# A change to a kernel

A Trainium2 kernel in raw Bass. Each change is traced through the code before it is run; then its result is given, and at the end why.

## The inputs

From the reference program:

~~~python
kernel_name = 'mk_recurrent_d1_jaxref_r4_9406a7'
_drawn_inputs = setup_inputs
def setup_inputs(seed: int=0):
    np.random.seed(seed)
    _w = jnp.asarray
    def _L0_attn_setup():
        import jax, jax.numpy as jnp
        import numpy as np
        import math
        EMBED_DIM = 256
        NUM_HEADS = 16
        HEAD_DIM = EMBED_DIM // NUM_HEADS
        key = jax.random.key(seed)
        ks = jax.random.split(key, 5)
        B, S, D = (2, 512, EMBED_DIM)
        s = 1.0 / math.sqrt(D)
        x = jax.random.normal(ks[0], (B, S, D), dtype=jnp.float32)
        W_qkv = jax.random.normal(ks[1], (3 * D, D), dtype=jnp.float32) * s
        b_qkv = jax.random.normal(ks[2], (3 * D,), dtype=jnp.float32) * 0.01
        W_out = jax.random.normal(ks[3], (D, D), dtype=jnp.float32) * s
        b_out = jax.random.normal(ks[4], (D,), dtype=jnp.float32) * 0.01
        return {'x': x, 'W_qkv': W_qkv, 'b_qkv': b_qkv, 'W_out': W_out, 'b_out': b_out}
    _L0_attn_in = _L0_attn_setup()
    def _L0_ffn_setup():
        import jax, jax.numpy as jnp
        import numpy as np
        B, S, H = (2, 1024, 256)
        I = 128
        E = 8
        TOPK = 2
        NGROUP = 2
        TOPK_GROUP = 1
        ROUTED_SCALE = 1.0
        def _silu(x):
            return x * jax.nn.sigmoid(x)
        key = jax.random.key(seed)
        ks = jax.random.split(key, 9)
        def w(k, shape, s=0.05):
            return jax.random.normal(k, shape, dtype=jnp.float32) * s
        return {'hidden_states': jax.random.normal(ks[0], (B, S, H), dtype=jnp.float32), 'router_weight': w(ks[1], (E, H)), 'correction_bias': w(ks[2], (E,)), 'w_gate': w(ks[3], (E, H, I)), 'w_up': w(ks[4], (E, H, I)), 'w_down': w(ks[5], (E, I, H)), 'sw_gate': w(ks[6], (H, I)), 'sw_up': w(ks[7], (H, I)), 'sw_down': w(ks[8], (I, H))}
    _L0_ffn_in = _L0_ffn_setup()
    _d = {'L0_attn_x': _L0_attn_in['x'], 'L0_attn_W_qkv': _L0_attn_in['W_qkv'], 'L0_attn_b_qkv': _L0_attn_in['b_qkv'], 'L0_attn_W_out': _L0_attn_in['W_out'], 'L0_attn_b_out': _L0_attn_in['b_out'], 'L0_ffn_router_weight': _L0_ffn_in['router_weight'], 'L0_ffn_correction_bias': _L0_ffn_in['correction_bias'], 'L0_ffn_w_gate': _L0_ffn_in['w_gate'], 'L0_ffn_w_up': _L0_ffn_in['w_up'], 'L0_ffn_w_down': _L0_ffn_in['w_down'], 'L0_ffn_sw_gate': _L0_ffn_in['sw_gate'], 'L0_ffn_sw_up': _L0_ffn_in['sw_up'], 'L0_ffn_sw_down': _L0_ffn_in['sw_down']}
    _x0 = _d['L0_attn_x']
    _d['L0_attn_x'] = jax.random.normal(jax.random.fold_in(jax.random.key(seed), 1), (4, 2048, 256), dtype=_x0.dtype)
    del _x0
    return _d
def setup_inputs(seed=0):
    import zlib
    import numpy as np
    out = dict(_drawn_inputs(seed))
    spreads = {}
    factors = {'L0_attn_b_qkv': 35.608,
     'L0_attn_b_out': 44.359,
     'L0_ffn_correction_bias': 14.972,
     'L0_ffn_router_weight': 3.602}
    for name, (base, spread) in spreads.items():
        noise = np.random.default_rng([zlib.crc32(name.encode()), seed]).standard_normal(out[name].shape)
        drawn = base * np.exp(spread * noise) if base else spread * noise
        out[name] = jnp.asarray(drawn.astype(out[name].dtype))
    for name, factor in factors.items():
        out[name] = (out[name] * factor).astype(out[name].dtype)
    return out
~~~

## The kernel

This version passes the check below. Parts that the changes do not touch are left out, as marked.

~~~python
import collections
import itertools
from contextlib import ExitStack
import numpy as np
import concourse.bass as bass
from concourse import mybir
ALU = mybir.AluOpType
ACT = mybir.ActivationFunctionType
AX = mybir.AxisListType
RMAX = bass.bass_isa.ReduceOp.max
F32 = mybir.dt.float32
BF16 = mybir.dt.bfloat16
# ... lines 13 to 15 left out
P = 128
B, S, D = 4, 2048, 256
H, HD = 16, 16
E, I = 8, 128
NE = E + 1
# ... lines 21 to 23 left out
NBLK = B * S // TB
BPB = S // TB
# ... lines 26 to 36 left out
RING = 3
SLOTS = 3
STACKS = 3
TILE_IN = 256
TILES_IN = 2 * B * S // TILE_IN + E
SLOTS_IN = TILES_IN * TILE_IN
WGU = 2 * DC * I
WROW = WGU + D
GROUP = 4
ROUTE_FROM, SIDE_FROM, NORMS_AT = 8, 8, 5
PREFIX_TURNS, LIST_TURN, LISTED_AFTER, TILES_AFTER = (31, 36), 61, 136, 16
# ... lines 48 to 58 left out
VW = 32
# ... lines 60 to 65 left out
SCORE = QS * QS * HD ** 0.5
# ... lines 67 to 69 left out
SHIFT_AT_Q, SHIFT_AT_K = 2.0 ** 8, 2.0 ** 12
# ... lines 71 to 128 left out
        before = [(i, k * P - min(lo, i * P + P) + 1) for i in reversed(range(k)) if i * P < lo]
# ... lines 130 to 158 left out
def plan():
    chunks, steps, at = [], [], {}
    for n in range(BH):
        limited = head_of(n) < LIMITED
        for kts in steps_of(n):
# ... lines 164 to 170 left out
            mine, base = [], 0
# ... lines 172 to 183 left out
def ring_slots():
    cold = [t for t in range(2 * TILES) if t % 2 != t % TILES // KT]
    for first in cold[4:]:
        for second in cold:
            if second < first + KT:
                continue
            order, slots = list(range(RING)), []
# ... lines 191 to 197 left out
def constants():
# ... lines 199 to 215 left out
    low = (np.arange(E)[None, :] < np.arange(E)[:, None]).astype(np.float32)
# ... lines 217 to 285 left out
def tokens_stage(nc, a, keep):
    gate_all = keep["gate_all"]
    with ExitStack() as ctx:
# ... lines 289 to 291 left out
        w_qkv = r.sb("w_qkv", [P, 2, DC, 3 * D], F16)
        w_r = r.sb("w_r", [P, 2, DC, E], F16)
        w_gu = r.sb("w_gu", [P, 2, DC, 2, NE, I], F16)
# ... lines 295 to 298 left out
        raw_gu = flat[:, at_gu:at_qkv].rearrange("p (c w e i) -> p c w e i", w=2, c=DC, e=NE)
        raw_qkv = flat[:, at_qkv:at_r].rearrange("p (c n) -> p c n", c=DC)
        raw_r = flat[:, at_r:at_r + DC * E].rearrange("p (c n) -> p c n", c=DC)
# ... lines 302 to 307 left out
        scale = r.sb("scale", [P, 4])
# ... lines 309 to 318 left out
        xT = r.sb("xT", [P, 2, 2, DC, TB], F16)
# ... lines 320 to 330 left out
        hid = spare_x[:, TB // 2:TB // 2 + TB]
# ... lines 332 to 339 left out
        PRODUCTS = [(c, w, x) for c in range(DC) for w, x in ((0, 0), (0, 1), (1, 0))]
# ... lines 341 to 361 left out
        w_high = r.sem("w_high")
        w_low = r.sem("w_low")
# ... lines 364 to 388 left out
        first_loads = [(ident[:], a["ident"]), (raw_qkv, wT), (raw_r, a["wT_router"].rearrange("(c p) n -> p c n", p=P))]
        for n, sw in enumerate(("sw_gate", "sw_up")):
            first_loads.append((raw_gu[:, :, n, E, :], a[sw].rearrange("(c p) i -> p c i", p=P)))
        PIECES = [(c, n) for c in range(DC) for n in range(2)]
        expert_loads = [(raw_gu[:, c, n, 0:E, :], a[("w_gate", "w_up")[n]][:, c * P:(c + 1) * P, :].rearrange("e p i -> p e i"))
                        for c, n in PIECES]
# ... lines 395 to 406 left out
        with nc.Block() as block:
            @block.sync
            def _(sp):
                def load_x(j):
                    sp.dma_start(x_raw[:, j % 3], block_rows(x_rows, j)).then_inc(x_in[j % 3], 16)
                def store_parts(j, ks):
                    b, g = divmod(j, BPB)
                    cols = slice(g * TB, (g + 1) * TB)
                    for k in ks:
                        m = ORDER[k]
                        first = b * H + 8 * (m % DC)
                        dst = (q_stack if m < DC else k_stack)[first:first + 8, :, cols]
                        sp.wait_ge(part1, 4 * j + k + 1)
                        sp.wait_ge(part2, 4 * j + k + 1)
                        for n, part in enumerate((0, 0, 1) if m < DC else (0, 1, 0)):
                            sp.dma_start(dst[:, n * HD + 1:(n + 1) * HD + 1, :], parts[:, k, part, :]).then_inc(parts_out[k], 16)
                def store_rest(j):
                    b, g = divmod(j, BPB)
                    cols = slice(g * TB, (g + 1) * TB)
                    sp.wait_ge(v_out, j + 1)
                    sp.dma_start(v_rows[j], v_block[:].rearrange("p h t d -> p (h t d)")).then_inc(v_stored, 16)
# ... lines 428 to 435 stand in the diff
                                 w_gu.bitcast(F32)[:, :, :, :, e, :].rearrange("p w c n i -> p (w c n) i")).then_inc(w_stored, 16)
                    sp.dma_start(row[:, WGU:WROW], w_d[:, e, :]).then_inc(w_stored, 16)
                def store_xn(j):
                    sp.wait_ge(xn_ready, j + 1)
                    sp.dma_start(block_rows(keep["xn"], j), x[:, j % 2]).then_inc(xn_stored[j % 2], 16)
# ... lines 441 to 457 left out
                    for group, sem in ((first_loads, raw_in), (loads, loaded)):
                        for dst, src in group:
                            sp.dma_start(dst, src).then_inc(sem, 16)
                load_x(1)
# ... lines 462 to 475 stand in the diff
                    store_parts(j, (2, 3))
                    store_rest(j)
                    if j == 1:
                        for k in range(3):
# ... lines 480 to 492 left out
            def _(pe):
# ... lines 494 to 501 left out
                def chunks(j, ms):
                    for m in ms:
                        for k, (c, w, x) in enumerate(PRODUCTS):
                            mm = pe.matmul(GU[:, m, :], w_qkv[:, w, c, m * P:(m + 1) * P], xT[:, j % 2, x, c, :],
                                           start=(k == 0), stop=(k == len(PRODUCTS) - 1))
                        mm.then_inc(qk_mm, 1)
                def k_chunks(j):
# ... lines 509 to 514 left out
                    chunks(j, ORDER[:2])
                def q_chunks(j):
                    if j > 0:
                        pe.wait_ge(hid_ready, j)
                    chunks(j, ORDER[2:])
                def values(j):
                    if j > 0:
                        pe.wait_ge(y_out, j)
                    for t in range(TT):
                        for k, (c, w, x) in enumerate(PRODUCTS):
                            mm = pe.matmul(VY[:, t // 2, (t % 2) * D:(t % 2 + 1) * D], xT[:, j % 2, x, c, t * P:(t + 1) * P],
                                           w_qkv[:, w, c, 2 * D:3 * D], start=(k == 0), stop=(k == len(PRODUCTS) - 1))
                    mm.then_inc(v_mm, 1)
                def router(j):
                    pe.wait_ge(qk_out, 4 * j + 2)
                    for t in range(TT):
                        for k, (c, w, x) in enumerate(PRODUCTS):
                            mm = pe.matmul(GU[:, 3, t * E:(t + 1) * E], xT[:, j % 2, x, c, t * P:(t + 1) * P],
                                           w_r[:, w, c, :], start=(k == 0), stop=(k == len(PRODUCTS) - 1))
                    mm.then_inc(logit_mm, 1)
                def gate_up(j):
                    if j + 1 < NBLK:
                        pe.wait_ge(qk_out, 4 * j + 4)
                    for n in range(2):
                        for k, (c, w, x) in enumerate(PRODUCTS):
                            mm = pe.matmul(shared_at(j)[:, n, :], w_gu[:, w, c, n, E, :], xT[:, j % 2, x, c, :],
                                           start=(k == 0), stop=(k == len(PRODUCTS) - 1))
                    mm.then_inc(gu_mm, 1)
                def own(j):
                    pe.wait_ge(squared, 2 * (j + 1))
                    pe.wait_ge(own_ready, DC * (j + 1))
                    for c in range(DC):
                        for n in range(3):
                            mm = pe.matmul(GU[n * VW:(n + 1) * VW, 2, :], head_sum[:, c, :], squares[:, n * DC + c, :],
                                           start=(c == 0), stop=(c == DC - 1))
                    mm.then_inc(own_mm, 1)
                def down(j):
                    pe.wait_ge(hid_ready, j + 1)
                    pe.wait_ge(v_out, j + 1)
                    for t in range(TT):
# ... lines 555 to 576 stand in the diff
                        gate_up(j)
                        k_chunks(j + 1)
                    down(j)
            @block.gpsimd
            def _(pool):
# ... lines 582 to 585 left out
                for j in range(NBLK):
# ... lines 587 to 589 left out
                    for k, m in enumerate(ORDER):
                        pool.wait_ge(part1, 4 * j + k + 1)
                        nc.gpsimd.tensor_tensor(parts[:, k, 1, :], qk[:, m, :], parts[:, k, 0, :],
                                                ALU.subtract).then_inc(part2, 1)
            @block.scalar
            def _(act):
                def high(n, dst, src):
                    nc.scalar.activation(dst, src, ACT.Copy, scale=scale[:, n:n + 1]).then_inc(w_high, 1)
                def size(dst, src):
                    nc.scalar.activation(dst, src, ACT.Abs).then_inc(sized, 1)
                def size_experts(k):
                    c, n = PIECES[k]
                    act.wait_ge(raw_e_in, 16 * len(PIECES))
                    if k > 0:
                        act.wait_ge(peaked_e_part, k)
                    nc.scalar.activation(size_e, raw_gu[:, c, n, 0:E, :].rearrange("p e i -> p (e i)"), ACT.Abs).then_inc(sized_e, 1)
                def high_experts(k):
                    c, n = PIECES[k]
                    act.wait_ge(scaled, 2)
                    high(3, w_gu[:, 0, c, n, 0:E, :], raw_gu[:, c, n, 0:E, :])
                def root(j):
                    act.wait_ge(var_ready, j + 1)
                    nc.scalar.activation(std[:], var[:], ACT.Sqrt).then_inc(std_ready, 1)
# ... lines 613 to 623 left out
                def take_logits(j):
                    act.wait_ge(logit_mm, j + 1)
                    nc.scalar.activation(logits[:, j * TT:(j + 1) * TT, :].rearrange("p t e -> p (t e)"), GU[:, 3, 0:TT * E],
                                         ACT.Copy, scale=undo[:, 1:2]).then_inc(logit_out, 1)
                def take_xT(j):
                    act.wait_ge(turned, j + 1)
                    if j > 1:
                        act.wait_ge(gu_mm, j - 1)
                    for c in range(DC):
                        nc.scalar.activation(xT[:, j % 2, 0, c, :], T[:, c, :], ACT.Copy, scale=XS).then_inc(xT_high, 1)
                def gated(j):
# ... lines 635 to 637 left out
                    nc.scalar.activation(hid[:], shared_at(j)[:, 0, :], ACT.Silu, scale=undo[:, 2:3]).then_inc(silu, 1)
                def take_v(j):
# ... lines 640 to 642 left out
                    for u in range(2):
                        ins = nc.scalar.activation(v_block[:, :, 2 * u:2 * u + 2, :], VY[:, u, :].rearrange("p (t h d) -> p h t d", t=2, d=HD),
                                                   ACT.Copy, scale=undo[:, 0:1])
                    ins.then_inc(v_out, 1)
                def shift_of(j):
# ... lines 648 to 650 left out
                    nc.scalar.activation(shift[HALF:HALF + H, :], GU[HALF:HALF + H, 2, :], ACT.Identity, bias=lift[HALF:HALF + H, :],
                                         scale=SHIFT_AT_Q / SCORE).then_inc(shift_ready, 1)
# ... lines 653 to 656 left out
                    nc.scalar.copy(gate_all[:, j * TT:(j + 1) * TT, :].rearrange("p t d -> p (t d)"),
                                   VY[:].rearrange("p a n -> p (a n)")).then_inc(y_out, 1)
                act.wait_ge(marks_set, 1)
                root(0)
                act.wait_ge(raw_in, 16 * len(first_loads))
# ... lines 662 to 676 stand in the diff
                    square(j, DC)
                    if j > 0:
                        keep_shared(j - 1)
                    split(j, 2)
                    square(j, 0)
# ... lines 682 to 686 left out
                    if j + 1 < NBLK:
                        take_xT(j + 1)
                    shift_of(j)
                    if SIZE_AT <= j < SIZE_AT + len(PIECES):
                        size_experts(j - SIZE_AT)
                    for k in range(len(PIECES)):
# ... lines 693 to 700 left out
            def _(dve):
# ... lines 702 to 708 left out
                def scales(lo, hi, n):
# ... lines 710 to 712 left out
                    once(v.tensor_scalar(top.bitcast(I32), top.bitcast(I32), mask, None, ALU.bitwise_and))
                    v.tensor_scalar(undo[:, lo:hi], top, 2.0 ** -14 / XS, None, ALU.mult)
                    once(v.reciprocal(scale[:, lo:hi], top))
                    last = v.tensor_scalar(scale[:, lo:hi], scale[:, lo:hi], 2.0 ** 14, None, ALU.mult)
                    if n == 0:
# ... lines 718 to 726 stand in the diff
                    v.tensor_reduce(peak[:, 4 + k:5 + k], size_e, AX.X, ALU.max).then_inc(peaked_e_part, 1)
                    if k == len(PIECES) - 1:
                        dve.wait_ge(peaked_e_part, k + 1)
# ... lines 730 to 736 stand in the diff
                    ln.begin(j)
                    dve.wait_ge(x_in[j % 3], 16 * (j // 3 + 1))
                    for t in range(TT):
                        last = v.bn_stats(stats[:, t, :], x_raw[:, j % 3, t, :])
                    ln(last)
                    v.memset(idle[:], 0.0)
                    for t in range(TT):
                        last = v.bn_aggr(mv[:, t, :], stats[:, t, :])
                    ln(last)
                    v.tensor_scalar(var[:], mv[:, :, 1], 1e-5, None, ALU.add).then_inc(var_ready, 1)
                def ln_apply(j):
                    dve.wait_ge(std_ready, j + 1)
                    if j > 1:
                        dve.wait_ge(turned, j - 1)
                        dve.wait_ge(xn_stored[j % 2], 16 * (j // 2))
                    ln(v.reciprocal(rstd[:], std[:]))
                    for t in range(TT):
                        ins = v.tensor_scalar(x[:, j % 2, t, :], x_raw[:, j % 3, t, :], mv[:, t, 0:1], rstd[:, t:t + 1], ALU.subtract, ALU.mult)
                    ins.then_inc(xn_ready, 1)
                    ln.end()
# ... lines 757 to 770 left out
                def take_xT(j):
                    if j > 1:
                        dve.wait_ge(gu_mm, j - 1)
                    for c in range(DC):
                        dve.wait_ge(xT_high, 2 * j + c + 1)
                        ins = v.scalar_tensor_tensor(out=xT[:, j % 2, 1, c, :], in0=T[:, c, :], scalar=XS, in1=xT[:, j % 2, 0, c, :],
                                                     op0=ALU.mult, op1=ALU.subtract)
                    ins.then_inc(xT_low, 1)
                def gated(j):
                    dve.wait_ge(silu, j + 1)
                    v.scalar_tensor_tensor(out=hid[:], in0=shared_at(j)[:, 1, :], scalar=undo[:, 2:3], in1=hid[:],
                                           op0=ALU.mult, op1=ALU.mult).then_inc(hid_ready, 1)
                def largest(j):
                    dve.wait_ge(own_mm, j + 1)
                    v.tensor_reduce(stat[0:3 * VW, j, :], GU[0:3 * VW, 2, :].rearrange("p (t n) -> p t n", n=P), AX.X, ALU.max).then_inc(own_read, 1)
                v.memset(one[:], 1.0)
                v.memset(lift[:], -LIFT * SHIFT_AT_Q).then_inc(marks_set, 1)
                ln_stats(0)
                ln_apply(0)
                peaks(0, size_qkv, 1)
# ... lines 791 to 820 stand in the diff
                    if j + 1 < NBLK:
                        take_xT(j + 1)
                    if SIZE_AT <= j < SIZE_AT + len(PIECES):
                        peak_experts(j - SIZE_AT)
# ... lines 825 to 827 left out
                    for k in range(len(PIECES)):
# ... lines 829 to 832 left out
def store_head(engine, keep, n, sems):
# ... lines 834 to 837 left out
    for g in range(BPB):
        rows = keep["out"][par][VW * g:VW * g + HD, :]
        engine.dma_start(dst[:, g], rows.rearrange("r (j c) -> r j c", c=width)).then_inc(sems[par], 16)
    engine.dma_start(line, keep["out"][par][HD:P:VW, :].rearrange("g (j c) -> g j c", c=width)).then_inc(sems[par], 16)
# ... lines 842 to 845 left out
def load_block(engine, a, keep, j, o, x, block_in):
    b, u = divmod(j, BPB)
    cols = slice(u * TB, (u + 1) * TB)
    heads = keep["weighted"].rearrange("(n r) q -> n r q", r=HD)
    for c in range(DC):
        n = b * H + 8 * c
        engine.dma_start(o[:, c, :], heads[n:n + 8, :, cols]).then_inc(block_in, 16)
    rows = a["x"].rearrange("b s d -> (b s) d")[j * TB:(j + 1) * TB, :]
    engine.dma_start(x, rows.rearrange("(t p) d -> p t d", p=P)).then_inc(block_in, 16)
def invert(dve, v, keep, b):
    recip, sums, parts, least, most = keep["recip"], keep["sums_in"], keep["recip_parts"], keep["least"], keep["most"]
# ... lines 857 to 872 left out
def prove(dve, v, keep, b):
    log, room, low, square, within = (keep[n] for n in ("recip", "room", "low", "square", "within"))
# ... lines 875 to 914 left out
def attend_stage(nc, a, keep):
    CHUNKS, STEPS, AT = plan()
    NC, NS = len(CHUNKS), len(STEPS)
    FOLDS = [0, *itertools.accumulate(len(c.folds) for c in CHUNKS)]
    FIRST_CHUNK = [min(i for i, c in enumerate(CHUNKS) if c.head == n) for n in range(BH)] + [NC]
    LAST_STEP = [max(i for i, s in enumerate(STEPS) if s.head == n) for n in range(BH)]
    READ_AT = [None, *(STEPS[CHUNKS[FIRST_CHUNK[n]].step].chunks[-1] for n in range(1, BH))]
# ... lines 922 to 924 left out
    ENDS = [*itertools.accumulate(c.width for c in CHUNKS)]
    BATCH = ENDS[NC - 1] // B
    due = lambda first, gap, count, c: min(count, max(0, (ENDS[c] - first) // gap + 1))
# ... lines 928 to 930 left out
    for g in range(NS):
        alone = len(STEPS[g].chunks) == 1
        second = alone and g % 2 == 1 and len(STEPS[g - 1].chunks) == 1
# ... lines 934 to 941 left out
    ORDER_AT = LIST_FROM + LISTED_AFTER
    FF_AT, ready = [], ORDER_AT + TILES_AFTER - 1
    ff_first = ENDS[ready]
    for i in range(TILES_IN):
# ... lines 946 to 952 stand in the diff
    MIX_FIRST, MIX_GAP = MIX_FROM * BATCH // 100, (MIX_TO - MIX_FROM) * BATCH // 100 // (NBLK * TT)
    ff_due = lambda part, c: [FF_TILES[part][c]] if c in FF_TILES[part] else []
    mix_due = lambda c: fresh(MIX_FIRST, MIX_GAP, NBLK * TT, c)
    chunk_at = lambda columns: next(c for c, end in enumerate(ENDS) if end >= columns) + 1
    after = lambda part, i, columns: min(NC, chunk_at(min(ENDS[FF_AT[i][part]] + columns, ENDS[-1])))
    fetch_at = lambda j, n: chunk_at(MIX_FIRST + (TT * (j - PAIRS_AHEAD) + TT // 2 * n) * MIX_GAP)
    gate_all = keep["gate_all"]
    NT = NBLK * TT
    GROUPS = 2 * NT // GROUP
    GAPS = [st.chunks[0] for st in STEPS]
    LIST_AT = [next(c for c in GAPS if c >= LIST_FROM + GROUP * (g + 1) + 2) for g in range(GROUPS)]
    assert len(set(LIST_AT)) == GROUPS
    with ExitStack() as ctx:
# ... lines 966 to 968 left out
        V = [r.sb(f"V{n}", [P, KT, VW]) for n in range(2)]
# ... lines 970 to 972 left out
        least, most = keep["least"], keep["most"]
# ... lines 974 to 985 left out
        high = keep["shift_in"][:].bitcast(F32).rearrange("p (n t) -> p n t", n=2)
        low = r.sb("low", [P, 2, NT])
        high_int = low[:].bitcast(I32)
        marks = early[:, 0:2 * GROUP * 208].bitcast(F16).rearrange("p (g k n) -> p g k n", g=2, k=GROUP)
        in_tile, listed_rows = (early[:, 2 * GROUP * 208 + n * 2 * TILES_IN:2 * GROUP * 208 + (n + 1) * 2 * TILES_IN] for n in range(2))
        w = early[:, 0:3 * WROW].rearrange("p (n k) -> p n k", k=WROW)
        xs = early[:, 3 * WROW:3 * WROW + 4 * D].rearrange("p (n t d) -> p n t d", t=2, d=D)
        free = 3 * WROW + 4 * D
        xT = early[:, free:free + DC * TILE_IN].bitcast(F16).rearrange("p (s c n) -> p s c n", s=2, c=DC)
        hid = early[:, free + DC * TILE_IN:free + (DC + 1) * TILE_IN]
        ys = r.sb("ys", [P, 2, 2, D])
        F = r.ps("F", [P, TB])
# ... lines 998 to 1063 left out
        PRODUCTS = [(c, wp, xp) for c in range(DC) for wp, xp in ((0, 0), (0, 1), (1, 0))]
        w_of = lambda i, part, c, n: w[:, i % 3, 0:WGU].bitcast(F16)[:, ((part * DC + c) * 2 + n) * I:((part * DC + c) * 2 + n + 1) * I]
        with nc.Block() as block:
            @block.sync
            def _(sp):
# ... lines 1069 to 1082 left out
                sp.dma_start(keep["stats"], keep["stat"][0:3 * VW].rearrange("p j t -> p (j t)")).then_inc(peaks_out, 16)
                def load_pair():
# ... lines 1085 to 1089 left out
                    sp.dma_start(k_peaks.rearrange("p b k -> p (b k)"),
                                 keep["stats"][VW:VW + H, :].unsqueeze(1).broadcast_to([H, P // H, B * KT])).then_inc(peaks_in, 16)
# ... lines 1092 to 1165 left out
            def _(pe):
# ... lines 1167 to 1185 left out
                def weighted_sum(s):
                    step = STEPS[s]
                    n, par, width = step.head, step.head % 2, block_of(step.head)
                    if step.kts[0] == 0:
                        pe.wait_ge(v_in, n + 1)
                        if n > 0:
                            pe.wait_ge(out_ready, n)
                    pe.wait_ge(expd, step.chunks[-1] + 1)
                    pe.wait_ge(faded, FOLDS[step.chunks[-1] + 1])
                    for k in step.kts:
                        lo, hi = window(n, k)
                        first, end = lo // width, hi // width
                        home, start = PLACE[s]
                        start += AT[n, k]
                        spans = probs[home][:, start:start + hi - lo].rearrange("p (j c) -> p j c", c=width)
                        for g in range(BPB):
                            mine = [x for x in range(first, end) if x % BPB == g]
                            if not mine:
                                continue
                            j0, col = mine[0] - first, mine[0] // BPB * width
                            mm = pe.matmul(O[VW * g:VW * (g + 1), col:col + width * len(mine)], V[par][:, k, :],
                                           spans[:, j0:j0 + BPB * (len(mine) - 1) + 1:BPB, :], start=(k == TOUCHED[n][g][0]), stop=(k == TOUCHED[n][g][1]),
                                           skip_group_check=True)
                    mm.then_inc(pv, 1)
                def prefixes(k):
                    flags = chosen[:].rearrange("p t e -> p (t e)")
                    if k == 0:
                        pe.wait_ge(route_loaded, 16 * len(route_loads))
                        pe.wait_ge(marked, 1)
                        pe.matmul(F[:], every[:], flags, start=True, stop=True).then_inc(prefixed, 1)
                    else:
                        pe.wait_ge(totals_out, 1)
                        pe.matmul(F[:], later[:], flags, start=True, stop=True).then_inc(prefixed, 1)
                def list_group(g):
                    pe.wait_ge(spotted, g + 1)
                    for k in range(GROUP):
                        mark = marks[:, g % 2, k]
                        mm = pe.matmul(F[:, 0:4 * TILES_IN], mark[:, 0:P], mark[:, P:P + 4 * TILES_IN], start=(g == 0 and k == 0),
                                       stop=(g == GROUPS - 1 and k == GROUP - 1), skip_group_check=True)
                    mm.then_inc(listed, 1)
                def turn_tile(i):
# ... lines 1227 to 1229 left out
                    for c in range(DC):
                        for t in range(2):
                            at = c * TILE_IN + t * P
                            mm = pe.transpose(F[:, at:at + P], xs[:, i % 2, t, c * P:(c + 1) * P], ident[:])
                    mm.then_inc(ff_turned, 1)
                def gate_up(i, n):
                    if n == 0:
                        pe.wait_ge(w_in[i % 3], 16 * (i // 3 + 1))
                        pe.wait_ge(xT_ready, i + 1)
# ... lines 1239 to 1251 stand in the diff
                summed = 0
                for s in range(NS):
                    for c in STEPS[s].chunks:
                        if c + SLOTS < NC:
                            scores(c + SLOTS)
                        if c in PREFIX_AT:
# ... lines 1258 to 1263 stand in the diff
                            gate_up(i, 0)
                        for i in ff_due("up", c):
                            gate_up(i, 1)
                        for i in ff_due("down", c):
                            down(i)
                    if s % 2 == 0 or len(STEPS[s].chunks) > 1:
                        for ready in range(summed, s):
                            weighted_sum(ready)
                        summed = s
                for ready in range(summed, NS):
                    weighted_sum(ready)
            @block.scalar
            def _(act):
                def gate_tanh(i):
                    act.wait_ge(ff_gu, 2 * i + 2)
                    if i > 0:
                        act.wait_ge(ff_half, i)
                    nc.scalar.activation(th[:], F[:, 0:TILE_IN], ACT.Tanh, scale=halve[:, 0:1]).then_inc(ff_tanh, 1)
                for c, chunk in enumerate(CHUNKS):
                    act.wait_ge(scored, c + 1)
                    home, side = PLACE[chunk.step]
                    if c == STEPS[chunk.step].chunks[0] and FREED[chunk.step] > 0:
                        act.wait_ge(pv, FREED[chunk.step])
                    start = chunk.runs[0][1]
                    nc.scalar.activation(probs[home][:, side + chunk.base:side + chunk.base + chunk.width],
                                         SC[:, c % SLOTS, start:start + chunk.width], ACT.Exp, scale=1 / SCORE).then_inc(expd, 1)
# ... lines 1290 to 1292 left out
            def _(dve):
# ... lines 1294 to 1322 left out
                def take_tile(i):
# ... lines 1324 to 1327 left out
                    v.tensor_scalar(flat, F[:], XS, None, ALU.mult).then_inc(xT_high, 1)
                    dve.wait_ge(xT_high, i + 1)
                    v.scalar_tensor_tensor(out=xT[:, 1].rearrange("p c n -> p (c n)"), in0=F[:], scalar=XS, in1=flat,
                                           op0=ALU.mult, op1=ALU.subtract).then_inc(xT_ready, 1)
                def take_order():
                    dve.wait_ge(listed, GROUPS)
                    v.tensor_copy(in_tile, F[:, 0:2 * TILES_IN]).then_inc(order_step, 1)
# ... lines 1335 to 1363 left out
                def take_y(i):
# ... lines 1365 to 1367 left out
                    v.tensor_copy(ys[:, i % 2].rearrange("p t d -> p (t d)"), F[:]).then_inc(ff_y, 1)
                def mix(t):
# ... lines 1370 to 1373 left out
                    for n, sem in enumerate((half_mixed, mixed)):
# ... lines 1375 to 1386 left out
                def route():
# ... lines 1388 to 1410 left out
                    for e in range(E - 1):
                        mine, rest = choice[:, :, e:e + 1].broadcast_to([P, NT, E - 1 - e]), choice[:, :, e + 1:E]
# ... lines 1413 to 1519 left out
                for n in range(BH):
                    b, h = divmod(n, H)
                    chunks = range(FIRST_CHUNK[n], FIRST_CHUNK[n + 1])
# ... lines 1523 to 1544 left out
                        for tile in ff_due("hid", c):
# ... lines 1546 to 1551 left out
def deliver_stage(nc, a, keep, out_dram):
    gate_all, w_o, inverse, spread = (keep[n] for n in ("gate_all", "w_o", "inverse", "spread"))
    inverse_in, w_o_in, inverted = keep["inverse_in"], keep["w_o_in"], keep["inverted"]
    sums, least, most, within = (keep[n] for n in ("sums_in", "least", "most", "within"))
    AHEAD, ROWS_OUT, INVERT_AT, PROVE_AT, CHECK_AT = 2 * BPB, 4, 4, 8, 12
    LAST = NBLK - 1
    with ExitStack() as ctx:
# ... lines 1559 to 1576 left out
        gated, summed, weighed, done, last_done = r.sem("gated"), r.sem("summed"), r.sem("weighed"), r.sem("done"), r.sem("last_done")
# ... lines 1578 to 1582 left out
        with nc.Block() as block:
# ... lines 1584 to 1635 left out
            def _(pe):
# ... lines 1637 to 1645 left out
                def project(j):
                    pe.wait_ge(scaled, j + 1)
                    if j > 1:
                        pe.wait_ge(summed, j - 1)
# ... lines 1650 to 1669 left out
            def _(dve):
                v = nc.vector
                def scale(j):
# ... lines 1673 to 1675 left out
                def finish(j):
# ... lines 1677 to 1680 left out
                    v.tensor_tensor(yy, Y[:, j % 2].rearrange("p a (b d) -> p (a b) d", d=D),
                                    b_all[:].unsqueeze(1).broadcast_to([P, TT, D]), ALU.add).then_inc(summed, 1)
                    dve.wait_ge(summed, j + 1)
# ... lines 1684 to 1721 left out
def general_tokens_stage(nc, a, keep):
    x_all, gate_all = keep["x_all"], keep["gate_all"]
    with ExitStack() as ctx:
# ... lines 1725 to 1728 left out
        w_qkv = r.sb("w_qkv", [P, 2, DC, 3 * D], F16)
        w_r = r.sb("w_r", [P, 2, DC, E], F16)
        w_gu = r.sb("w_gu", [P, 2, DC, 2, NE, I], F16)
# ... lines 1732 to 1735 left out
        raw_gu = flat[:, at_gu:at_qkv].rearrange("p (c w e i) -> p c w e i", w=2, c=DC, e=NE)
        raw_qkv = flat[:, at_qkv:at_r].rearrange("p (c n) -> p c n", c=DC)
        raw_r = flat[:, at_r:at_r + DC * E].rearrange("p (c n) -> p c n", c=DC)
# ... lines 1739 to 1743 left out
        scale = r.sb("scale", [P, 3])
# ... lines 1745 to 1754 left out
        xT = r.sb("xT", [P, 2, 2, DC, TB], F16)
# ... lines 1756 to 1764 left out
        hid = r.sb("hid", [P, 2, TB])
# ... lines 1766 to 1781 left out
        PRODUCTS = [(c, w, x) for c in range(DC) for w, x in ((0, 0), (0, 1), (1, 0))]
# ... lines 1783 to 1799 left out
        w_high = r.sem("w_high")
        w_low = r.sem("w_low")
# ... lines 1802 to 1850 left out
        with nc.Block() as block:
# ... lines 1852 to 1891 left out
            def _(pe):
# ... lines 1893 to 1920 left out
                def chunks(par, ms):
# ... lines 1922 to 1930 left out
                def body(j, par, last):
# ... lines 1932 to 1943 left out
                    pe.wait_ge(w_high, 2 + DC)
                    pe.wait_ge(w_low, 2 + DC)
# ... lines 1946 to 1963 left out
                pe.wait_ge(w_high, 2)
                pe.wait_ge(w_low, 2)
# ... lines 1966 to 1972 left out
            def _(pool):
# ... lines 1974 to 1976 left out
                def split(j):
                    for k, m in enumerate(ORDER):
                        pool.wait_ge(part1, 4 * j + k + 1)
                        pool.wait_ge(qk_out, 4 * j + k + 1)
                        nc.gpsimd.tensor_tensor(rest[:], qk[:, m, :], parts[:, k % 2, 0, :],
                                                ALU.subtract).then_inc(rest_ready, 1)
                        pool.wait_ge(part2, 4 * j + k + 1)
                        pool.wait_ge(rest_ready, 4 * j + k + 1)
                        nc.gpsimd.tensor_tensor(parts[:, k % 2, 2, :], rest[:], parts[:, k % 2, 1, :],
                                                ALU.subtract).then_inc(part3, 1)
# ... lines 1987 to 2003 left out
            def _(act):
                def high(n, dst, src):
                    nc.scalar.activation(dst, src, ACT.Copy, scale=scale[:, n:n + 1]).then_inc(w_high, 1)
                def size(dst, src):
                    nc.scalar.activation(dst, src, ACT.Abs).then_inc(sized, 1)
                def root():
                    return nc.scalar.activation(std[:], var[:], ACT.Sqrt)
# ... lines 2011 to 2018 left out
                def take_xT(j, par):
                    act.wait_ge(turned, j + 1)
                    for c in range(DC):
                        nc.scalar.activation(xT[:, par, 0, c, :], T[:, c, :], ACT.Copy, scale=XS).then_inc(xT_high, 1)
                def body(j, par, last):
                    split(j, 0)
                    for e in range(NE):
                        act.wait_ge(gu_mm, NE * j + e + 1)
                        act.wait_ge(down_mm, NE * j + max(e - 1, 0) + 1)
                        nc.scalar.activation(hid[:, e % 2, :], GU[:, 2 * (e % 2), :], ACT.Silu,
                                             scale=undo[:, 2:3]).then_inc(silu, 1)
                        if e == 0:
                            act.wait_ge(logit_mm, j + 1)
                            nc.scalar.activation(score[:].rearrange("p t e -> p (t e)"), Y[:, 0, 0:TT * E], ACT.Sigmoid,
                                                 scale=undo[:, 1:2]).then_inc(sig, 1)
# ... lines 2034 to 2040 left out
                        if e == STATS_AT + 1 and not last:
                            act.wait_ge(var_ready, j + 2)
                            root().then_inc(std_ready, 1)
# ... lines 2044 to 2050 left out
                root().then_inc(std_ready, 1)
# ... lines 2052 to 2070 left out
            def _(dve):
# ... lines 2072 to 2088 left out
                def low_part(n, w, raw):
                    dve.wait_ge(w_high, n + 1)
                    v.scalar_tensor_tensor(out=w[:, 1], in0=raw, scalar=scale[:, n:n + 1], in1=w[:, 0],
                                           op0=ALU.mult, op1=ALU.subtract).then_inc(w_low, 1)
                def tile_of(j, t):
                    return x_all[:, bass.ds(j * TT + t, 1), :].rearrange("p o d -> p (o d)")
                def ln_stats(j):
                    ln.begin(j)
                    dve.wait_ge(x_in, 16 * (j + 1))
                    for t in range(TT):
                        last = v.bn_stats(stats[:, t, :], tile_of(j, t))
                    ln(last)
                    v.memset(idle[:], 0.0)
                    for t in range(TT):
                        last = v.bn_aggr(mv[:, t, :], stats[:, t, :])
                    ln(last)
                    v.tensor_scalar(var[:], mv[:, :, 1], 1e-5, None, ALU.add).then_inc(var_ready, 1)
                def ln_apply(j):
                    dve.wait_ge(std_ready, j + 1)
                    ln(v.reciprocal(rstd[:], std[:]))
                    for t in range(TT):
                        ins = v.tensor_scalar(x[:, t, :], tile_of(j, t), mv[:, t, 0:1], rstd[:, t:t + 1], ALU.subtract, ALU.mult)
                    ins.then_inc(xn_ready, 1)
                    ln.end()
# ... lines 2113 to 2131 left out
                def weights(j):
                    step(v.tensor_tensor(tie[:], tie[:], lower[:].unsqueeze(1).broadcast_to([P, TT, E, E]), ALU.mult))
                    step(v.tensor_tensor(beat[:], beat[:], tie[:], ALU.add))
                    step(v.tensor_reduce(rank[:], beat[:], AX.X, ALU.add))
                    step(v.scalar_tensor_tensor(out=comb[:], in0=rank[:], scalar=1.5, in1=score[:], op0=ALU.is_lt, op1=ALU.mult))
                    step(v.tensor_reduce(wsum[:], comb[:], AX.X, ALU.add))
                    step(v.tensor_scalar(wsum[:], wsum[:], 1e-20, None, ALU.add))
                    step(v.reciprocal(wrec[:], wsum[:]))
                    step(v.tensor_tensor(comb[:], comb[:], wrec[:].unsqueeze(2).broadcast_to([P, TT, E]), ALU.mult))
# ... lines 2141 to 2149 left out
                def shifts_of(j):
# ... lines 2151 to 2158 left out
                    v.tensor_tensor(shift[:, 2, :], own, shift[:, 1, :], ALU.subtract).then_inc(shift_ready, 1)
                def take_xT(j, par):
                    for c in range(DC):
                        dve.wait_ge(xT_high, 2 * j + c + 1)
                        ins = v.scalar_tensor_tensor(out=xT[:, par, 1, c, :], in0=T[:, c, :], scalar=XS, in1=xT[:, par, 0, c, :],
                                                     op0=ALU.mult, op1=ALU.subtract)
                    ins.then_inc(xT_low, 1)
                def body(j, par, last):
# ... lines 2167 to 2180 left out
                    for e in range(NE):
                        dve.wait_ge(silu, NE * j + e + 1)
                        v.scalar_tensor_tensor(out=hid[:, e % 2, :], in0=GU[:, 2 * (e % 2) + 1, :], scalar=undo[:, 2:3],
                                               in1=hid[:, e % 2, :], op0=ALU.mult, op1=ALU.mult).then_inc(hid_ready, 1)
# ... lines 2185 to 2225 left out
                for c in range(DC):
                    dve.wait_ge(w_high, 2 + c + 1)
                    low = w_gu[:, 1, c].rearrange("p w e i -> p (w e i)")
                    high = w_gu[:, 0, c].rearrange("p w e i -> p (w e i)")
                    v.scalar_tensor_tensor(out=low, in0=flat_gu(c), scalar=scale[:, 2:3], in1=high,
                                           op0=ALU.mult, op1=ALU.subtract).then_inc(w_low, 1)
# ... lines 2232 to 2258 left out
def general_attention_stage(nc, a, keep, tag):
    SLOT, BACK = ring_slots()
    with ExitStack() as ctx:
# ... lines 2262 to 2273 left out
        least = r.sb("least", [P, TB])
# ... lines 2275 to 2297 left out
        with nc.Block() as block:
            @block.sync
            def _(sp):
                def load_v(n, par):
                    sp.dma_start(V_raw[par][:].rearrange("p t d -> p (t d)"), keep["values"][bass.ds(n * P, P), :]).then_inc(v_loaded[par], 16)
                def store(n, par):
                    sp.wait_ge(recip_ready, 4 * (n + 1))
                    lines = keep["recips"][bass.ds(n * BPB, BPB), :]
                    sp.dma_start(lines, recip[HD:P:VW, :]).then_inc(recip_out, 16)
                    sp.wait_ge(recip_out, 16 * (n + 1))
                    sp.dma_start(recip_all[:], lines.unsqueeze(1).broadcast_to([BPB, VW, TB])).then_inc(recip_in, 16)
# ... lines 2309 to 2328 left out
            def _(pool):
                def stage_v(turn, par):
                    pool.wait_ge(v_loaded[par], 16 * (turn + 1))
                    nc.gpsimd.tensor_tensor(V[par][:, :, 0:HD], V_raw[par][:], V[par][:, :, HD:VW], ALU.mult).then_inc(v_in, 1)
# ... lines 2333 to 2343 left out
            def _(pe):
# ... lines 2345 to 2356 left out
                def weighted_sum(n, par, kt):
                    if kt == 0:
                        pe.wait_ge(v_in, n + 1)
                        pe.wait_ge(out_ready, n + 1)
                    pe.wait_ge(expd, TILES * n + 2 * kt + 2 + RING)
                    for g in range(BPB):
                        mm = pe.matmul(O[VW * g:VW * (g + 1), par, :], V[par][:, kt, :],
                                       probs[kt % DEPTH][:, g * TB:(g + 1) * TB], start=(kt == 0), stop=(kt == KT - 1))
                    mm.then_inc(pv, 1)
# ... lines 2366 to 2738 left out
~~~

## The check

Each version is built for the chip and then run in the instruction-level simulator with its race detector on. The run must end, and the outputs must be finite and agree with the reference within bounds. A version can fail by a data race, a semaphore race, a deadlock, NaN or inf, wrong values, a read of memory that it has not written, or a refusal by the build. The simulator fills memory that was never written with NaN and refuses most reads of bytes that still belong to an earlier tile.

## Change 1, to the kernel above

~~~diff
--- before.py
+++ after.py
@@ -428,8 +428,8 @@
                     sp.wait_ge(shift_ready, j + 1)
                     sp.dma_start(q_stack[b * H:(b + 1) * H, 0, cols], shift[HALF:HALF + H, :]).then_inc(shift_out, 16)
                 def store_weights(e):
-                    sp.wait_ge(w_high, 3 + len(PIECES))
-                    sp.wait_ge(w_low, 3 + len(PIECES))
+                    sp.wait_ge(w_high, 5 + len(PIECES))
+                    sp.wait_ge(w_low, 5 + len(PIECES))
                     sp.wait_ge(loaded, ALL_LOADED)
                     row = keep["w_rows"][e * P:(e + 1) * P, :]
                     sp.dma_start(row[:, 0:WGU].rearrange("p (k i) -> p k i", i=I // 2),
@@ -462,14 +462,13 @@
                 load_x(2)
                 store_xn(0)
                 load_x(3)
-                store_xn(1)
                 for j in range(NBLK):
                     store_parts(j, (0, 1))
                     if j + 4 < NBLK:
                         sp.wait_ge(xn_ready, j + 2)
                         load_x(j + 4)
-                    if j + 2 < NBLK:
-                        store_xn(j + 2)
+                    if j + 1 < NBLK:
+                        store_xn(j + 1)
                     if j == 0:
                         for dst, src in expert_loads:
                             sp.dma_start(dst, src).then_inc(raw_e_in, 16)
@@ -555,22 +554,29 @@
                         mm = pe.matmul(VY[:, t // 2, (t % 2) * D:(t % 2 + 1) * D], hid[:, t * P:(t + 1) * P],
                                        w_d[:, E, :], start=True, stop=True)
                     mm.then_inc(down_mm, 1)
+                def weights(n):
+                    pe.wait_ge(w_high, n)
+                    pe.wait_ge(w_low, n)
                 pe.wait_ge(raw_in, 16 * len(first_loads))
                 turn(0)
-                pe.wait_ge(w_high, 2)
-                pe.wait_ge(w_low, 2)
+                weights(1)
                 k_chunks(0)
                 for j in range(NBLK):
+                    if j == 0:
+                        weights(2)
                     q_chunks(j)
                     if j == NBLK - 1:
                         gate_up(j)
+                    if j == 0:
+                        weights(3)
                     values(j)
+                    if j == 0:
+                        weights(4)
                     router(j)
                     if j + 1 < NBLK:
                         turn(j + 1)
                     if j == 0:
-                        pe.wait_ge(w_high, 3)
-                        pe.wait_ge(w_low, 3)
+                        weights(5)
                         pe.wait_ge(loaded, ALL_LOADED)
                     own(j)
                     if j + 1 < NBLK:
@@ -662,15 +668,15 @@
                 size(size_qkv, raw_qkv.rearrange("p c n -> p (c n)"))
                 size(size_r, raw_r.rearrange("p c n -> p (c n)"))
                 size(size_s.rearrange("p (c n i) -> p c n i", c=DC, n=2), raw_gu[:, :, :, E, :])
+                take_xT(0)
                 act.wait_ge(scaled, 1)
-                high(0, w_qkv[:, 0], raw_qkv)
+                for m in (1, 0, 2):
+                    high(0, w_qkv[:, 0, :, m * D:(m + 1) * D], raw_qkv[:, :, m * D:(m + 1) * D])
                 high(1, w_r[:, 0], raw_r)
-                take_xT(0)
                 high(2, w_gu[:, 0, :, :, E, :], raw_gu[:, :, :, E, :])
-                root(1)
                 for j in range(NBLK):
-                    if j + 2 < NBLK:
-                        root(j + 2)
+                    if j + 1 < NBLK:
+                        root(j + 1)
                         warm_up()
                     for k in range(2):
                         split(j, k)
@@ -718,9 +724,9 @@
                         once(last)
                         last = v.tensor_scalar(undo_q[:], undo[:, 0:1], QS, None, ALU.mult)
                     last.then_inc(scaled, 1)
-                def low_part(n, w, raw):
-                    dve.wait_ge(w_high, n + 1)
-                    v.scalar_tensor_tensor(out=w[:, 1], in0=raw, scalar=scale[:, n:n + 1], in1=w[:, 0],
+                def low_part(n, order, high, low, raw):
+                    dve.wait_ge(w_high, order)
+                    v.scalar_tensor_tensor(out=low, in0=raw, scalar=scale[:, n:n + 1], in1=high,
                                            op0=ALU.mult, op1=ALU.subtract).then_inc(w_low, 1)
                 def peak_experts(k):
                     dve.wait_ge(sized_e, k + 1)
@@ -730,7 +736,7 @@
                         v.tensor_reduce(peak[:, 3:4], peak[:, 4:8], AX.X, ALU.max).then_inc(peaked_e, 1)
                 def low_experts(k):
                     c, n = PIECES[k]
-                    dve.wait_ge(w_high, 4 + k)
+                    dve.wait_ge(w_high, 6 + k)
                     v.scalar_tensor_tensor(out=w_gu[:, 1, c, n, 0:E, :], in0=raw_gu[:, c, n, 0:E, :], scalar=scale[:, 3:4],
                                            in1=w_gu[:, 0, c, n, 0:E, :], op0=ALU.mult, op1=ALU.subtract).then_inc(w_low, 1)
                 def ln_stats(j):
@@ -791,30 +797,28 @@
                 peaks(1, size_r, 2)
                 peaks(2, size_s, 3).then_inc(peaked, 1)
                 scales(0, 3, 0)
-                low_part(0, w_qkv, raw_qkv)
-                low_part(1, w_r, raw_r)
                 take_xT(0)
-                dve.wait_ge(w_high, 3)
-                v.scalar_tensor_tensor(out=w_gu[:, 1, :, :, E, :], in0=raw_gu[:, :, :, E, :], scalar=scale[:, 2:3],
-                                       in1=w_gu[:, 0, :, :, E, :], op0=ALU.mult, op1=ALU.subtract).then_inc(w_low, 1)
+                for k, m in enumerate((1, 0, 2)):
+                    cols = slice(m * D, (m + 1) * D)
+                    low_part(0, 1 + k, w_qkv[:, 0, :, cols], w_qkv[:, 1, :, cols], raw_qkv[:, :, cols])
+                low_part(1, 4, w_r[:, 0], w_r[:, 1], raw_r)
+                low_part(2, 5, w_gu[:, 0, :, :, E, :], w_gu[:, 1, :, :, E, :], raw_gu[:, :, :, E, :])
                 ln_stats(1)
-                ln_apply(1)
                 dve.wait_ge(loaded, ALL_LOADED)
                 v.tensor_scalar(b_qk[:], b_qk[:], QS, None, ALU.mult).then_inc(biased, 1)
                 dve.wait_ge(biased, 1)
-                ln_stats(2)
                 for j in range(NBLK):
                     if j > 0:
                         gated(j - 1)
                     take_qk(j, 0)
                     take_qk(j, 1)
-                    if j + 2 < NBLK:
-                        ln_apply(j + 2)
+                    if j + 1 < NBLK:
+                        ln_apply(j + 1)
                     for c in range(DC):
                         take_qk(j, 2 + c)
                         product(j, c)
-                    if j + 3 < NBLK:
-                        ln_stats(j + 3)
+                    if j + 2 < NBLK:
+                        ln_stats(j + 2)
                     if j == NBLK - 1:
                         gated(j)
                     largest(j)
@@ -946,7 +950,7 @@
         FF_AT.append({})
         for part, apart in FF_APART:
             least = ff_first + i * FF_EACH if part == "turn" else 0
-            ready = next(st.chunks[0] for s, st in enumerate(STEPS) if (len(st.chunks) > 1 or s % 2 == 1) and st.chunks[0] >= ready + apart and ENDS[st.chunks[0]] >= least)
+            ready = next(st.chunks[0] for s, st in enumerate(STEPS) if (len(st.chunks) > 1 or s % 2 == 0) and st.chunks[0] >= ready + apart and ENDS[st.chunks[0]] >= least)
             FF_AT[i][part] = ready
     FF_TILES = {part: {FF_AT[i][where] + later: i for i in range(TILES_IN)} for part, (where, later) in FF_PARTS.items()}
     assert 100 * ENDS[FF_AT[-1]["down"] + 1] < (MIX_FROM - 4) * BATCH
@@ -1239,13 +1243,17 @@
                         if i > 0:
                             pe.wait_ge(ff_hid, i)
                     for k, (c, wp, xp) in enumerate(PRODUCTS):
-                        mm = pe.matmul(F[:, n * TILE_IN:(n + 1) * TILE_IN], w_of(i, wp, c, n), xT[:, xp, c, :], start=(k == 0), stop=(k == len(PRODUCTS) - 1))
+                        for g in range(BPB):
+                            mine = slice(VW * g, VW * (g + 1))
+                            mm = pe.matmul(F[mine, n * TILE_IN:(n + 1) * TILE_IN], w_of(i, wp, c, n)[:, mine], xT[:, xp, c, :], start=(k == 0),
+                                           stop=(k == len(PRODUCTS) - 1), skip_group_check=True)
                     mm.then_inc(ff_gu, 1)
                 def down(i):
                     pe.wait_ge(ff_hid, i + 1)
                     for t in range(2):
-                        mm = pe.matmul(F[:, t * D:(t + 1) * D], hid[:, t * P:(t + 1) * P], w[:, i % 3, WGU:WROW],
-                                       start=True, stop=True)
+                        for g in range(BPB):
+                            mm = pe.matmul(F[VW * g:VW * (g + 1), t * D:(t + 1) * D], hid[:, t * P + VW * g:t * P + VW * (g + 1)], w[:, i % 3, WGU:WROW],
+                                           start=True, stop=True, skip_group_check=True)
                     mm.then_inc(ff_down, 1)
                 for c in range(SLOTS):
                     scores(c)
@@ -1258,6 +1266,7 @@
                             prefixes(PREFIX_AT.index(c))
                         if c in LIST_AT:
                             list_group(LIST_AT.index(c))
+                    for c in STEPS[s].chunks:
                         for i in ff_due("turn", c):
                             turn_tile(i)
                         for i in ff_due("gate", c):
~~~

### Trace

1. The diff, hunk by hunk.
 - `store_weights`: thresholds on `w_high`/`w_low` go from 3+4 to 5+4.
 - Sync loop: `store_xn(1)` before the loop is gone; the loop stores `xn` of j+1 instead of j+2.
 - PE: `weights(n)` waits with n = 1..5 between `k_chunks(0)`, `q_chunks`, `values`, `router`, `own`.
 - ScalarE: `take_xT(0)` moves ahead of `scaled`; `high(0)` splits into three column parts (1, 0, 2); `root(1)` is gone and the loop does `root(j + 1)`.
 - VectorE: `low_part` takes explicit operands; `low_experts` waits 6+k; `take_xT(0)` moves first; layer norm runs one block ahead, not two.
 - `FF_AT`: the parity for single-chunk steps goes from odd to even.
 - `gate_up`/`down` of the attend stage: each matmul becomes BPB matmuls of 32 stationary columns into quadrants of `F`.
 - PE loop: the ff work moves into a second loop over `STEPS[s].chunks`.

2. Weight counts. ScalarE now issues `high` five times: qkv columns m=1, m=0, m=2, then router, then shared. The experts add 4, total 9. `store_weights` waits 5+4 = 9. `low_experts(k)` follows the expert high k, whose count is 5+k+1 = 6+k; it matches. VectorE `low_part` waits 1, 2, 3, 4, 5 and raises `w_low` to 5.

3. Which columns does PE read at each count? `chunks` reads `w_qkv[:, w, c, m*P:(m+1)*P]`, with m in `ORDER`. `store_parts` sends m < DC to `q_stack` and others to `k_stack`; `k_chunks` uses `ORDER[:2]`, `q_chunks` `ORDER[2:]`. `store_parts` uses all four k with m; the names imply that the first two are K chunks, m = 2, 3, columns 256..511, which is part m=1 (D = 256). `weights(1)` covers them. `q_chunks(0)` reads columns 0..255, second part, `weights(2)`. `values` reads 2D..3D, third part, `weights(3)`. `router` reads `w_r`, count 4. `gate_up(0)` and everything later follows `weights(5)`. `ORDER` itself is left out, but the names agree. NBLK = 8·... is large, so `gate_up(0)` never runs before `weights(5)`.

4. Does the moved `take_xT(0)` deadlock? ScalarE waits `turned` 1. PE's `turn(0)` waits `raw_in` and presumably `xn_ready` 1. VectorE issues `ln_apply(0)` before `peaks`, needing `std_ready` 1 from `root(0)`, which precedes `raw_in` on ScalarE. `peaks` needs `sized` from ScalarE, issued before `take_xT(0)`. VectorE then does `scales`, raising `scaled`, then `take_xT(0)` waiting `xT_high` 1 and 2. ScalarE has issued those before it waits for `scaled`. `XS` is a constant. VectorE's `low_part` waits `w_high` 1. No cycle. Reads of `undo` and `xT` are unaffected: `k_chunks(0)` must wait for `xT_low` in omitted lines 509 to 514.

5. Layer norm order. `ln_stats(1)` before the loop; iteration 0: `ln_apply(1)`, `ln_stats(2)`. ScalarE `root(j+1)` at iteration j waits `var_ready` j+2. At j=0 that is 2, from `ln_stats(1)`, issued before the loop. At j=1 it is 3, from `ln_stats(2)` at the end of VectorE iteration 0. `ln_stats(2)` comes after `take_qk` of block 0 and before `largest(0)`; it needs only `x_in[2]`. `ln_apply(j+1)` waits `std_ready` j+2, from ScalarE at the start of iteration j. VectorE gets there after `take_qk(j,0..1)`. ScalarE's `split` needs part work from those takes, fine.
   `turn(j+1)` on PE waits `xn_ready` j+2, from `ln_apply(j+1)`, placed before `take_qk(j,2)`. PE does `q_chunks(j)`, `values`, `router`, which waits `qk_out` 4j+2, then `turn(j+1)`. `take_qk(j,2)` needs `q_chunks(j)`, already issued. No cycle.
   `mv` reuse: `ln_stats(j+2)` overwrites `mv` after `ln_apply(j+1)` read it; `ln.begin`/`ln.end` bracket it as before. `var` is read by ScalarE `root(j+1)` and overwritten in `ln_stats(j+2)`, after VectorE waited `std_ready` j+2. `std` is rewritten by `root(j+2)` after `var_ready` j+3, whose VectorE instruction follows `ln_apply(j+1)` through the `ln` chain.

6. Buffers of `x`. `ln_apply(j)` writes `x[:, j % 2]`, waiting `turned` j-1 and `xn_stored[j%2]` 16*(j//2). For j=2, at iteration 1: `turned` 1, `xn_stored[0]` 16 from `store_xn(0)`. For j=3 at iteration 2: `xn_stored[1]` 16 from `store_xn(1)`, issued in sync iteration 0. Good.
   Is the sync queue blocked? Iteration 0: `store_parts(0,(0,1))`, `wait_ge(xn_ready, 2)`, `load_x(4)`, `store_xn(1)`. `xn_ready` 2 comes from `ln_apply(1)`, after `take_qk(0,0..1)`; `part1`/`part2` of k=0,1 come from those. No wait on later blocks.
   `load_x(4)` overwrites `x_raw[:, 1]`, holding block 1: `ln_apply(1)` read it and raised `xn_ready` 2. `load_x(3)` overwrites slot 0 after `store_xn(0)`'s wait. Good. Loads are enough: `ln_stats(2)` needs block 2, loaded earlier. Iteration j loads j+4 for `ln_stats(j+4)` at iteration j+2.
   Final: NBLK-1 stored at j = NBLK-2. All blocks 0..NBLK-1 are stored once.
   `take_xT(j+1)` by ScalarE follows `turned` j+2; T reuse by `turn` depends on `xT_low` as before.

7. `low_part` for raw slices: was `raw_qkv` aliased with `x`/`xT` memory? `raw_qkv` is a view of `flat`, shared by other views such as `raw_gu` and `raw_r`. `hid = spare_x[:, TB // 2:...]` is a spare region with omitted home. `take_xT(0)` writes `xT`, its own allocation. `raw_qkv` is read by VectorE up to `low_part` 3; later writers wait for something in omitted lines. `expert_loads` write `raw_gu` expert parts, issued in sync iteration 0 after `xn_ready` 2. Formerly `xn_ready` 2 also came after all low parts; now `ln_apply(1)` is still later in VectorE program order. Any region overlapping is not shown.

8. Does a wait left out depend on absolute `w_high`/`w_low`? Lines 441 to 457, 509 to 514, 587 to 589, 757 to 770 are not printed; the printed names of both semaphores are all adapted. `squares` or `parts` aliasing cannot be judged.

9. Attend stage, quadrant split. `w_of(...)[:, mine]` is K=128 by 32 columns of stationary, output `F[32g:32g+32, n*256:...]`. The stationary slice columns 32g..32g+31 produce output rows 32g.. . For `down`, `hid[:, t*P+32g : +32]` gives token rows 32g.. . BPB = S // TB = 4 with TB = 512, so four quadrants cover 128. Row group is the whole array, so only column tiles differ.
   Accumulation: per quadrant, k=0 has start, clearing the bank's bits in that quadrant only (the Trainium skill's PSUM page). For n=1, start clears the bits of n=0 columns, finished by then, with data kept. Each quadrant's six products accumulate in order. `I`=128 weights columns fit. F16 stationary with F32 `down` operands as before.
   Completion: `mm.then_inc` on the last matmul; the TensorE page states matmuls complete in program order, even across tiles.

10. The `FF_AT` parity and the loops. `weighted_sum` runs when s is even or the step has several chunks. ff work now sits at single-chunk even steps or multi-chunk steps. For a multi-chunk step, does the second loop change order against other uses of `F`? `FF_AT` takes first chunks; `FF_PARTS` adds `later`, so a part may fall on a later chunk. Scores and prefixes and lists of the step now precede all ff parts. `ORDER_AT` starts after the lists, and `turn` starts at `ready` ≥ ORDER_AT + 15, so `F` is not shared with lists.
   Could scores moved ahead deadlock? `scores(c+3)` waits on `expd` c+1 for the SC slot. For a two-chunk step (c, c+1), PE now waits `expd` c+2 before ff work due at c. ScalarE issues `gate_tanh(i)` at some chunk, waiting `ff_gu` 2i+2 from `gate_up(i,1)`. If tanh is placed ahead of the exp of c+1 and `gate_up` is due at c, PE would need `expd` of c+1 and ScalarE would need `ff_gu` first. The tanh placement lies in `FF_PARTS` (lines 48 to 58), whose offset is left out. Likewise VectorE folds for `faded`. Both parity and loop were evidently set to make ff work adjacent to `weighted_sum`, both in quadrant form. The parts' apart values in `FF_APART` are unprinted, so the cycle is a possibility, not shown.
   Also the constraints `assert 100 * ENDS[FF_AT[-1]["down"] + 1] < ...` may shift; parity shift moves parts by about a step, and `FF_EACH` pins turns by columns.

11. Weighing. The counts, columns, buffers and quadrant accumulation close. The riskiest new access is `q_chunks(0)` reading `w_qkv` columns 0..255, closed by `weights(2)`. The residual risk is a cycle between the `scores` moved ahead of `gate_up` and `gate_tanh`, decided by unprinted offsets. The forecast is a pass, with deadlock as the alternative.

Verdict before the run: it passes the check (chance of passing: 77 in 100).

### Result

The version deadlocked.

~~~text
DeadlockException: Deadlock detected!
simulate(): machine quiescent with 37 timeline(s) still parked — deadlock:
  Core 0: DVE waits for PE, PE waits for DVE.
  The program has branches, so an instruction said to be still to come may never run.
  Core 0: DVE is stuck at I-28520 (EventSemaphore, just before kernel.py:1322): pv_att (Sem174) is 422 and must be >= 424. PE I-14654 (Matmult, kernel.py:1210) would add 1, but comes 12 instructions after I-14641, where PE is stuck; 417 more instructions would add to it.
  Core 0: PE is stuck at I-14641 (Matmult, kernel.p
~~~

## Trying a fix

VectorE has `pv_att` at 422 and needs 424; PE is parked before the sum of step 422, and the message is cut before PE's own semaphore. In the PE loop, step 424 is even, so its flush would run `weighted_sum` for 422 and 423. The parity `s % 2 == 0` now lets single-chunk ff work fall on such a step, ahead of that flush. The ff work waits for VectorE, while VectorE, likely reading out the finished head at `READ_AT`, waits for both sums. Twelve instructions ahead is too near for a whole 24-matmul `gate_up`, yet fits the eight matmuls of `down`. At an odd step the previous even step has already flushed. A repair can raise `pv` through step s - 1 before the ff work; moving the flush keeps the new parity and the sums beside the quadrant matmuls.

~~~diff
--- before.py
+++ after.py
@@ -1267,4 +1267,8 @@
                         if c in LIST_AT:
                             list_group(LIST_AT.index(c))
+                    if s % 2 == 0 or len(STEPS[s].chunks) > 1:
+                        for ready in range(summed, s):
+                            weighted_sum(ready)
+                        summed = s
                     for c in STEPS[s].chunks:
                         for i in ff_due("turn", c):
@@ -1276,8 +1280,4 @@
                         for i in ff_due("down", c):
                             down(i)
-                    if s % 2 == 0 or len(STEPS[s].chunks) > 1:
-                        for ready in range(summed, s):
-                            weighted_sum(ready)
-                        summed = s
                 for ready in range(summed, NS):
                     weighted_sum(ready)
~~~

At step 424 PE now issues sums 422 and 423 first, `pv` reaches 424, VectorE goes on and can serve the ff wait. The sums need `expd` and `faded` only for earlier chunks, and the scores already issued likely need later exponentials. The new risk is a VectorE ff part placed before a fold that those sums need. The scores moved ahead in multi-chunk steps remain a second risk. Both rest on left-out offsets; a pass is likelier. Chance of passing: 76 in 100.

The patched version passed the check.

The run confirms that the flush ahead of the ff work clears the deadlock; it does not show which wait held PE, and the read at `READ_AT` was a guess at left-out lines. The patch cures the fault and keeps the whole change; the ff work gives up its place ahead of the pending sums. The patched version was not run on a chip.

## Why change 1 failed

The deciding rule is that of an in-order queue: an increment which stands behind a wait cannot help to satisfy that wait. It comes from the PE loop as printed, where the flush followed the ff work. Before the change, ff work at an odd single-chunk step s had one sum pending, that of step s - 1, not two, because the flush at step s - 1 stops at sum s - 2; the printed lines do not settle why no head boundary collided there.

The waits are real semaphore waits. By the Trainium skill's page on debugging hangs, an unsatisfiable set of them is a kernel hang, so a chip would likely hang too (not run).

The trace in hindsight. Step 10 went wrong. It stated that "`weighted_sum` runs when s is even" and that ff work sits at even steps, then looked for a cycle only through the `scores` moved ahead and ScalarE's tanh, with a passing word on VectorE's folds. It read the parity and the loop as set to put the two kinds of work side by side, and did not ask which comes first.

The printed code shows the ff loop above `for ready in range(summed, s)`. It also shows `pe.wait_ge(ff_hid, i + 1)` and `pe.wait_ge(xT_ready, i + 1)`, which make PE wait for VectorE, and `READ_AT` and `LAST_STEP`, whose names suggest that VectorE waits for a head's finished sums. Counting `pv` before the flush at an even s that follows a single-chunk step gives s - 2, while the message shows VectorE waiting for s: 422 against 424.

The cycle over `scores` that step 10 suspected, and that step 11 named as the residual risk, is not the one reported; the patched version keeps that second loop and passes.

To carry over. When a change moves work to other steps of an in-order queue, count which increments are still pending behind it there, and check whether the engine that must feed the moved work waits for them first, above all at the boundary between heads.
